# A change to a kernel

A Trainium2 kernel in raw Bass. Each change is traced through the code before it is run; then its result is given, and at the end why.

## The inputs

From the reference program:

~~~python
kernel_name = 'mk_adaln_ffn_d2_seqx_r2_8f540e'
~~~

The reference program's inputs, by name, type and shape:

~~~text
x: float32 [4, 1024, 1024]
fside_BxSxS_0: float32 [4, 1024, 1024]
cond_512: float32 [4, 256]
L0_cond_w: float32 [1024]
L0_cond_u: float32 [1024]
L0_ffn_weight: float32 [1024, 1024]
L0_ffn_scale_weight: float32 [1024]
L0_ffn_bias: float32 [1024]
L1_cond_w: float32 [1024]
L1_cond_u: float32 [1024]
L1_ffn_norm_w: float32 [1024]
L1_ffn_router_w: float32 [32, 1024]
L1_ffn_w1: float32 [32, 1024, 1024]
L1_ffn_w2: float32 [32, 512, 1024]
L1_ffn_sg: float32 [1024, 1024]
L1_ffn_su: float32 [1024, 1024]
L1_ffn_sd: float32 [1024, 1024]
~~~

## The kernel

This version passes the check below. Parts that the changes do not touch are left out, as marked.

~~~python
import concourse.bass as bass
from concourse import mybir
from contextlib import ExitStack
import numpy as np
BATCH, SEQ, CH, COND = 4, 1024, 1024, 256
EXPERTS, TOPK, INNER = 32, 4, 512
SHARED = 1024
P = 128
CB = CH // P
TOK = BATCH * SEQ
TT = TOK // P
BLOCKS = BATCH * CB
HALF = SEQ // 2
# ... lines 14 to 16 left out
FILLS_PER_UNIT = 8
UNITS_PER_HALF = BLOCKS // HALVES
STEPS = FILLS_PER_UNIT * UNITS_PER_HALF
ROUTED_TILES = TOK * TOPK // P + EXPERTS
LIST_TILES = ROUTED_TILES + 2
CAPACITY = TOK // P
COLUMNS = EXPERTS * CAPACITY
PUTS = 4
EARLY = TT - HT
GROUPS = 6
GC = CB * 2 * INNER // 4
HC = GC // 2
# ... lines 29 to 40 stand in the diff
D_AT = {step_d(o): o for o in range(CB)}
def adaln_moe(nc, x_t, side_t, cond, w_all, u_all, lin_sb, norm_w, router_t, shared_w, expert_w, out):
    f32, f32r, bf16 = mybir.dt.float32, mybir.dt.float32r, mybir.dt.bfloat16
    i32, u32 = mybir.dt.int32, mybir.dt.uint32
    ALU, ACT, AX = mybir.AluOpType, mybir.ActivationFunctionType, mybir.AxisListType
    ds = bass.ds
    ratio_dram = nc.dram_tensor("ratio_dram", (BLOCKS * P, SEQ), f32).ap()
    gated_dram = nc.dram_tensor("gated_dram", (BLOCKS * P, SEQ), f32).ap()
    rows_dram = nc.dram_tensor("rows_dram", (TOK + P, CH), f32).ap()
    slots_dram = nc.dram_tensor("slots_dram", (P * COLUMNS, 2), i32).ap()
    split_dram = nc.dram_tensor("split_dram", (STEPS * 2 * P, PIECE), i32).ap()
    ctx = ExitStack()
    with ctx:
        def sb(name, cols, dt=f32):
            return ctx.enter_context(nc.sbuf_tensor(name, [P, cols], dt))
        def sem(name):
            return ctx.enter_context(nc.semaphore(name))
        OP = CB * HALF
        with nc.sbuf_tensor("plain", [P, 6 * OP + 2 * SLOTS * PIECE], f32) as plain:
            plain = plain[:, :]
        halves = sb("halves", 6 * OP + 2 * SLOTS * PIECE, f32r)
# ... lines 62 to 68 left out
        split_part = lambda m, part: split_w[m].rearrange("p (j w c) -> p w j c", j=2, w=2)[:, part]
        C1 = [plain[:, 2 * OP + o * HALF:2 * OP + (o + 1) * HALF] for o in range(CB)]
        ZROWS = plain[:, 0:OP].rearrange("p (t c) -> p t c", t=HT)
        EW = GROUPS * GC
        whi, wlo = ([halves[:, (2 * q + part) * GC:(2 * q + part + 1) * GC] for q in range(GROUPS)] for part in range(2))
        xhi, xlo = halves[:, 2 * EW:2 * EW + 1024], halves[:, 2 * EW + 1024:2 * EW + 2048]
        ahi, alo = halves[:, 2 * EW + 2048:2 * EW + 2560], halves[:, 2 * EW + 2560:2 * EW + 3072]
        SCAN = 8 * SEQ
        part0 = SCAN + OP
        work = sb("work", part0 + 11 * HALF)
        K, X, EK, EKV, W, F, G, N = (work[:, i * SEQ:(i + 1) * SEQ] for i in range(8))
        side_of, x_of = (K, X), (X, K)
# ... lines 81 to 87 stand in the diff
        act = work[:, EW + 2048:EW + 2560]
        slots = work[:, part0 + 7 * HALF:part0 + 11 * HALF].bitcast(i32)
        cols = R[:, 0:LIST_TILES].bitcast(i32)
        no_slots = plain[:, 0:2 * COLUMNS].bitcast(i32)
        RESET, LG, CAND, INCL, SPARE = K, X, EK, F, G
        HOT = [b.bitcast(bf16)[:, i * SEQ:(i + 1) * SEQ] for b in (EKV, W) for i in range(2)]
        chosen = N[:, 0:512].bitcast(bf16)
# ... lines 95 to 99 left out
        acc = sb("acc", TT * EXPERTS)
# ... lines 101 to 105 left out
        decay = sb("decay", 2 * BLOCKS)
        uu = sb("uu", 2 * BLOCKS)
        open_part, past, edge, cap, low = (sb(name, 2 * BLOCKS) for name in ("open_part", "past", "edge", "cap", "low"))
        edge_in = sb("edge_in", 2)
        ww = sb("ww", 2 * CB)
        lsb = sb("lsb", 2 * CB)
        nrm = sb("nrm", CB)
        rw = sb("rw", CB * EXPERTS)
        ident = sb("ident", P)
        ones = sb("ones", P)
        before = sb("before", P, bf16)
        allb = sb("allb", P, bf16)
        tf = sb("tf", BATCH)
        half_tf = sb("half_tf", BATCH)
        neg_gain = sb("neg_gain", BLOCKS)
        cuts = sb("cuts", EXPERTS, i32)
        row_idx = sb("row_idx", 1, i32)
# ... lines 123 to 128 stand in the diff
        ps_cnt = ps[3]
        ps_h, ps_xt, ps_y = ps[0], ps[3], ps[2]
        ps_at = [ps[1][:, 0:256], ps[1][:, 512:768]]
        s = {}
        for name in (
            "k_in x_in ramp consts_in cond_in kc ek ekv euk h_fwd h_edge h_bwd h_all den g_ln g_inv nf n_edge nb "
            "wv_done num newton1 newton2 sig_steps sig_x gated gated_raw ratio ratio_out gated_out "
            "split_hi split_lo split_pe chunk product read_out c_hi c_lo sig1_steps sig1 c1 z sq z_hi z_lo res "
            "z_tr logits sums z_copy z_out mean r_ln r_exp newton_r r_set l_copy l_tr l_acc silu_steps silu_sig "
            "a_hi_s a_lo_s o_tr o_copy o_out prep prep_act masks rt rt_act rt_mask rt_pe cnt_copy "
# ... lines 139 to 141 left out
        ).split():
            s[name] = sem(name)
        ONE_AHEAD = (
            "o_tr o_copy o_out gated w_lo num ratio ratio_out gated_out a_tr w1_read w2_read act_done x_lo y_lo y_hi"
        ).split()
        piece_sem = [[sem(f"piece_in{i}_{j}") for j in range(2)] for i in range(SLOTS)]
        raw_sem = [sem(f"raw_in{m}") for m in range(4)]
# ... lines 149 to 155 stand in the diff
            eng.sem_inc(s["apart"], 1)
        def wait(eng, name, value):
            if not (isinstance(value, int) and value <= 0):
                eng.wait_ge(s[name], value)
        def arrived(h, k):
            return (h * (STEPS // SLOTS) + (k // SLOTS + 1)) * 16
        def cl_arrived(h, c):
# ... lines 163 to 165 left out
        def before_all(h):
            return isinstance(h, int) and h < 0
        def final(h, which=HALVES - 1):
            return isinstance(h, int) and h == which
        def number(step, first):
            return L_AT[step] if first and step < 2 * CB else step - CB
        def products(h, first):
            return [(i, number(i, first)) for i in range(STEPS) if not (first and i in D_AT)]
        def x_added(h, o, first):
            return h * STEPS + (number(step_l(o), first) + 1)
        def summed(h, o):
            return (h + 1) * STEPS + ((o if final(h) else step_d(o)) - CB + 1)
        def scaled_gate(h, j):
            return h * STEPS + (CB + 2 * j + 1)
# ... lines 180 to 185 left out
        staged = lambda q, part: stage[:, q * GC + part.start:q * GC + part.stop]
        def expert_loop(eng, opening, head, tile, close):
# ... lines 188 to 194 left out
            with eng.Fori(1, EXPERTS) as e:
                first = eng.value_load(cuts[0:1, ds(e - 1, 1)], min_val=0, max_val=ROUTED_TILES - 2) + 2
                end = eng.value_load(cuts[0:1, ds(e, 1)], min_val=1, max_val=ROUTED_TILES - 2) + 2
                head(first, e)
                with eng.If(first + 1 < end):
                    with eng.Fori(first + 1, end) as g:
                        tile(g, e)
            close(eng.value_load(cuts[0:1, EXPERTS - 1:EXPERTS], min_val=1, max_val=ROUTED_TILES - 2) + 1)
        def with_halves(eng, unit, fill, tail, alone, weights=lambda: None):
# ... lines 204 to 208 left out
            def last_alone(i):
                fill(-1, STEPS - FILLS_PER_UNIT + i, first=False, prev=False, next_=True)
# ... lines 211 to 214 left out
            for q in range(UNITS_PER_HALF):
                unit(2 * UNITS_PER_HALF + q, q % 2, lambda i: fill(0, q * FILLS_PER_UNIT + i, first=True, prev=False, next_=True))
            with eng.Fori(1, HALVES - 2) as h:
                for q in range(UNITS_PER_HALF):
                    unit(h * UNITS_PER_HALF + (2 * UNITS_PER_HALF + q), q % 2,
                         lambda i: fill(h, q * FILLS_PER_UNIT + i, first=False, prev=True, next_=True))
            for h in range(HALVES - 2, HALVES):
                for i in range(STEPS):
                    fill(h, i, first=False, prev=True, next_=h < HALVES - 1)
            tail()
        @block.sync
        def _(sp):
            for name in ONE_AHEAD:
                sp.sem_inc(s[name], 1)
            for done in split_sem:
                sp.sem_inc(done, 1)
            sp.sem_inc(s["split_pe"], 4)
            sp.sem_inc(s["split_lo"], 2)
            sp.dma_start(ww[:, :], w_all).then_inc(s["cond_in"], 16)
            sp.dma_start(work[:, 0:BATCH * COND], cond.to_broadcast([P, BATCH * COND])).then_inc(s["cond_in"], 16)
            for dst, src in ((uu, u_all), (lsb, lin_sb), (nrm, norm_w), (rw, router_t)):
                sp.dma_start(dst[:, :], src).then_inc(s["consts_in"], 16)
            def load_piece(h, k, step):
                for j in range(2):
                    wait(sp, "chunk" if j == 0 else "product", h * STEPS + (k - SLOTS + 1))
                    sp.dma_start(piece[k % SLOTS][j].bitcast(i32), split_dram[(2 * step + j) * P:(2 * step + j + 1) * P, :])\
                        .then_inc(piece_sem[k % SLOTS][j], 16)
            first_half = [(k, i) for i, k in products(0, True)]
            def next_piece(h, k, first, next_):
                ahead = k + AHEAD
                if ahead < STEPS - CB:
                    load_piece(h, ahead, dict(first_half)[ahead] if first else ahead + CB)
                else:
                    load_piece(h, ahead, ahead - (STEPS - CB) if next_ else step_d(ahead - (STEPS - CB)))
            def load_cl(h, c):
                rows, cols = half_rows(h, c)
                if c < 2:
                    wait(sp, "c1", (h - 1) * CB + (CB - 2 + c + 1))
                else:
                    wait(sp, "c_lo", h * CB + (c - 1))
                sp.wait_ge(s["gated_out"], ((h // 2) * CB + (c + 1)) * 16 + 1)
                sp.dma_start(RL[c % 2], gated_dram[rows, cols]).then_inc(rl_sem[c % 2], 16)
            def load_rl(h, o):
                rows, cols = half_rows(h, o)
                if o < 2:
                    sp.wait_ge(s["c_lo"], h * CB + (CB - 2 + o + 1))
                else:
                    sp.wait_ge(s["c1"], h * CB + (o - 1))
                if o == 0:
                    sp.wait_ge(s["ratio_out"], (h // 2 + 1) * CB * 16 + 1)
# ... lines 265 to 282 stand in the diff
                if final(h, HALVES - 2) and i == 2:
# ... lines 284 to 290 stand in the diff
                sp.dma_start(rows_dram[ds(h * HALF, HALF), :].rearrange("(t p) c -> p t c", p=P), ZROWS).then_inc(s["z_out"], 16)
            def store_zeros():
                sp.wait_ge(s["zero_set"], 1)
                sp.dma_start(rows_dram[TOK:TOK + P, :], SPARE).then_inc(s["zero_out"], 16)
            def store_out(h, o):
                sp.wait_ge(s["o_copy"], h * CB + (o + 2))
                to = out[ds(h * HALF, HALF), o * P:(o + 1) * P].rearrange("(t p) c -> p t c", p=P)
                sp.dma_start(to, RS.rearrange("p (t c) -> p t c", c=P)).then_inc(s["o_out"], 16)
# ... lines 299 to 301 left out
            def load_group(j, q):
                sp.dma_start(stage[:, q * GC:(q + 1) * GC], expert_w[(j * GROUPS + q) * P:(j * GROUPS + q + 1) * P, :])\
                    .then_inc(w_in[q], 16)
            def tail():
                sp.wait_ge(s["cols_set"], 1)
                for o in range(CB):
                    if o + AHEAD < CB:
                        load_piece(HALVES, o + AHEAD - CB, step_d(o + AHEAD))
# ... lines 310 to 313 left out
                sp.wait_ge(s["read_out"], HALVES * STEPS)
# ... lines 315 to 317 left out
            def load_raw(u, m):
                sp.wait_ge(s["split_pe"], u * 4 + (m + 1))
                sp.dma_start(raw_w[m], shared_w[ds((u * 4 + m) * P, P), :]).then_inc(raw_sem[m], 16)
# ... lines 321 to 329 left out
            def weights():
                for m in range(4):
                    sp.wait_ge(split_sem[m], 8 * 16 + 1)
                for k, i in first_half[:AHEAD]:
                    load_piece(0, k, i)
            sp.wait_ge(s["prep"], 1)
            sp.dma_start(K, side_t[0:P, :]).then_inc(s["k_in"], 16)
            sp.wait_ge(s["gated"], 1)
            sp.dma_start(X, x_t[0:P, :]).then_inc(s["x_in"], 16)
            for m in range(4):
                load_raw(0, m)
            with_halves(sp, unit, fill, tail, alone, weights)
            def load_weights(j):
                for q in range(GROUPS):
                    sp.wait_ge(s["w_lo"], (j - 1) * PIECES + (2 * q + 3 if q < 4 else q + 6))
                    sp.dma_start(stage[:, q * GC:(q + 1) * GC],
                                 expert_w[ds((j * GROUPS + q) * P, P), :]).then_inc(w_in[q], 16)
            load_weights(1)
            with sp.Fori(2, EXPERTS) as j:
                load_weights(j)
        @block.gpsimd
        def _(pool):
            pool.memset(ident[:, :], 0.0).then_inc(s["masks"], 1)
# ... lines 353 to 365 stand in the diff
            pool.memset(no_slots, 0).then_inc(s["fill_set"], 1)
            pool.wait_ge(s["fill_set"], 1)
            pool.iota(no_slots.rearrange("p (c w) -> p c w", w=2)[:, :, 0], pattern=[[0, COLUMNS]],
                      base=TOK, channel_multiplier=1).then_inc(s["fill_set"], 1)
            pool.wait_ge(s["fill_set"], 2)
            pool.dma_start(slots_dram.rearrange("(p c) w -> p (c w)", p=P), no_slots).then_inc(s["fill_out"], 16)
            def gather_rows(g):
                at = pool.value_load(cols[0:1, ds(g, 1)], min_val=0, max_val=COLUMNS - 1)
# ... lines 374 to 380 left out
            def add_rows(g):
# ... lines 382 to 387 left out
                pool.indirect_dma_start(out[:, :], bass.IndirectOffsetOnAxis(add_idx[:, :].bitcast(u32), 0),
                                        y, None, compute_op=ALU.add).then_inc(s["y_out"], 16)
# ... lines 390 to 398 left out
            def clip(u, par):
                pool.wait_ge(s["k_in"], (u + 1) * 16)
                wait(pool, "h_fwd", u * 2)
                wait(pool, "ekv", u)
# ... lines 403 to 424 left out
            pool.wait_ge(s["res"], HALVES * CB)
# ... lines 426 to 445 left out
        def _(sc):
# ... lines 447 to 451 left out
            sc.activation(ww[:, :], ww[:, :], ACT.Exp, scale=-1.0).then_inc(s["prep_act"], 1)
            def sigmoid(place, src, steps, n, out_sem, bias=0.0):
                sc.activation(place, src, ACT.Exp, scale=-1.0, bias=bias).then_inc(s[steps], 1)
                sc.wait_ge(s[steps], n * 2 + 1)
                sc.activation(place, place, ACT.Ln, bias=ones[:, 0:1]).then_inc(s[steps], 1)
                sc.wait_ge(s[steps], n * 2 + 2)
                sc.activation(place, place, ACT.Exp, scale=-1.0).then_inc(s[out_sem], 1)
# ... lines 459 to 464 left out
            def load_x(u, par):
                sc.wait_ge(s["wv_done"], 2 * u)
                sc.dma_start(x_of[par], x_t[ds(u % BLOCKS * P, P), :]).then_inc(s["x_in"], 16)
            def unit(u, par, fill):
                fill(0)
                def edges(l):
# ... lines 471 to 473 left out
                    sc.activation(edge_in[:, 0:1], F[:, SEQ - 1:SEQ], ACT.Copy, scale=edge[:, at]).then_inc(s["h_edge"], 1)
                    sc.wait_ge(s["nf"], u * 2 + l + 1)
                    apart(sc)
                    sc.activation(edge_in[:, 1:2], G[:, SEQ - 1:SEQ], ACT.Copy, scale=edge[:, at]).then_inc(s["n_edge"], 1)
                def euk(l):
# ... lines 479 to 483 left out
                    sc.activation(W, side_of[par], ACT.Exp, bias=uu[:, ds(u + l * BLOCKS, 1)]).then_inc(s["euk"], 1)
                def inverse(l):
# ... lines 486 to 490 left out
                    sc.activation(N, F, ACT.Ln).then_inc(s["g_ln"], 1)
# ... lines 492 to 494 left out
                    sc.activation(N, N, ACT.Exp, scale=-1.0).then_inc(s["g_inv"], 1)
# ... lines 496 to 498 left out
                sigmoid(x_of[par], x_of[par], "sig_steps", u, "sig_x")
# ... lines 500 to 534 left out
            def silu(h, j):
                k = CB + 2 * j
                sc.wait_ge(s["product"], h * STEPS + (k + 1))
                wait(sc, "read_out", h * STEPS + k)
                sigmoid(SG, bank(k % 4), "silu_steps", h * CB + j, "silu_sig")
            def act_hi(h, j):
                sc.wait_ge(s["read_out"], scaled_gate(h, j) + 1)
                if j == 0:
                    wait(sc, "product", h * STEPS + CB)
# ... lines 544 to 547 left out
                sc.activation(RS, OUT_BANK, ACT.Copy).then_inc(s["o_copy"], 1)
            def rows_copy(h, o):
                sc.wait_ge(s["z_tr"], h * CB + (o + 1))
                sc.activation(ZROWS[:, :, o * P:(o + 1) * P], Z_BANK.rearrange("p (t c) -> p t c", t=HT), ACT.Copy)\
                    .then_inc(s["z_copy"], 1)
            def fill(h, i, first, prev, next_):
                if prev and i == 0:
# ... lines 555 to 561 stand in the diff
                            wait(sc, "sums", h * CB + o)
                            sc.activation(SQ, C1[o], ACT.Square).then_inc(s["sq"], 1)
                    for o in range(CB):
# ... lines 565 to 579 stand in the diff
                        rows_copy(h, CB - 1)
                        sc.wait_ge(s["logits"], (h + 1) * CB)
                        sc.wait_ge(s["z_lo"], h * CB + (CB - 1))
                        sc.activation(Z0[0:EXPERTS, :], LOGIT_BANK[0:EXPERTS, :], ACT.Copy).then_inc(s["l_copy"], 1)
                    for j in range(CB):
                        if i == step_g(j) + 1:
                            silu(h, j)
                    for j in range(CB - 1):
                        if i == step_g(j) + 2:
# ... lines 589 to 595 stand in the diff
                            if c == 0 and before_all(h):
                                sc.wait_ge(s["fill_out"], 16)
                            sc.activation(chi[:, c * HALF:(c + 1) * HALF], RL[c % 2], ACT.Copy).then_inc(s["c_hi"], 1)
                if final(h, HALVES - 2) and i == 2 * CB + 6:
                    weigh_choices(0, EARLY, 1)
                if final(h) and i == 2 * CB + 5:
                    weigh_choices(EARLY, TT, 3)
# ... lines 603 to 606 left out
            def tail():
                act_hi(HALVES - 1, CB - 1)
                sc.wait_ge(s["z_out"], 16 * HALVES)
                for o in range(CB):
                    if o == 4:
                        sc.wait_ge(s["product"], HALVES * STEPS - CB)
# ... lines 613 to 618 left out
                sc.wait_ge(s["product"], HALVES * STEPS)
                for q in range(4, GROUPS):
                    split_part_hi(0, q, parts(q)[0])
            def split_x(g, after=True):
                if after:
                    sc.wait_ge(s["w1_read"], (g - 1) * 4 + 5)
                sc.wait_ge(s["x_tr"], g + 1)
                sc.activation(xhi, ps_xt[:, :], ACT.Copy).then_inc(s["x_hi"], 1)
            def split_part_hi(j, q, part):
# ... lines 628 to 634 stand in the diff
            sc.wait_ge(s["prep"], PREP + 3)
            sc.activation(past[:, :], open_part[:, :], ACT.Ln).then_inc(s["prep_act"], 1)
            sc.wait_ge(s["prep"], PREP + 8)
            side_exp(0)
            with_halves(sc, unit, fill, tail, alone)
            def split_weights(j, q, g):
                sc.wait_ge(s["w1_read"] if q < 4 else s["w2_read"],
                           (g - 1) * 4 + (q + 2) if q < 4 else (g - 1) * 2 + (q - 2))
                for part in parts(q):
                    split_part_hi(j, q, part)
# ... lines 645 to 651 left out
            def weigh(g):
# ... lines 653 to 655 left out
                sc.activation(y[:, 0:512], ps_y[:, 0:512], ACT.Copy, scale=gain_of(g)).then_inc(s["y_hi"], 1)
# ... lines 657 to 681 left out
        def _(ve):
# ... lines 683 to 686 left out
            ve.tensor_scalar(half_tf[:, :], tf[:, :], 0.5, 0.5, ALU.mult, ALU.add).then_inc(s["prep"], 1)
            for b in range(BATCH):
                ve.tensor_scalar(neg_gain[:, b * CB:(b + 1) * CB], tf[:, b:b + 1].to_broadcast([P, CB]), -0.2, -0.8,
                                 ALU.mult, ALU.add).then_inc(s["prep"], 1)
# ... lines 691 to 697 left out
            ve.tensor_scalar(open_part[:, :], decay[:, :], -1.0, 1.0, ALU.mult, ALU.add).then_inc(s["prep"], 1)
            ve.wait_ge(s["prep"], PREP + 1)
            ve.scalar_tensor_tensor(open_part[:, :], decay[:, :], 1.0, open_part[:, :], ALU.add, ALU.mult).then_inc(s["prep"], 1)
# ... lines 701 to 712 left out
            def unit(u, par, fill):
# ... lines 714 to 717 left out
                for l in range(2):
# ... lines 719 to 721 left out
                    ve.tensor_tensor_scan(F, d, EK, 0.0, ALU.mult, ALU.add).then_inc(s["h_fwd"], 1)
                    if l == 0:
                        ve.wait_ge(s["ekv"], u + 1)
                    ve.tensor_tensor_scan(G, d, EKV, 0.0, ALU.mult, ALU.add).then_inc(s["nf"], 1)
                    ve.wait_ge(s["h_fwd"], n + 1)
                    ve.wait_ge(s["h_edge"], n + 1)
                    ve.tensor_tensor_scan(F[:, ::-1], d, F[:, ::-1], edge_in[:, 0:1], ALU.mult, ALU.add).then_inc(s["h_bwd"], 1)
# ... lines 729 to 731 left out
                    ve.scalar_tensor_tensor(F, W, cap[:, at], F, ALU.min, ALU.add).then_inc(s["h_all"], 1)
# ... lines 733 to 737 left out
                    ve.tensor_tensor_scan(G[:, ::-1], d, G[:, ::-1], edge_in[:, 1:2], ALU.mult, ALU.add).then_inc(s["nb"], 1)
# ... lines 739 to 741 left out
                    ve.tensor_tensor(G, G, W, ALU.add).then_inc(s["num"], 1)
# ... lines 743 to 769 left out
            def rank(t0, t1, choices):
                n, at = t1 - t0, tiles_of(t0, t1)
                logits, cand = LG[:, at], CAND[:, at]
                by_t = lambda a: a.rearrange("p (t o) -> p t o", o=1).to_broadcast([P, n, EXPERTS])
                if choices[0] == 0:
                    done(ve.tensor_copy(te(logits), acc3[:, t0:t1, :]))
                for k in choices:
                    top, mark, hot = tops[:, k * TT + t0:k * TT + t1], marks[:, k * TT + t0:k * TT + t1], HOT[k][:, at]
                    done(ve.reduce_max(top, te(logits), axis=AX.X))
                    done(ve.tensor_tensor(te(cand), te(logits), by_t(top), ALU.is_equal))
# ... lines 780 to 782 left out
                    done(ve.scalar_tensor_tensor(logits, hot, -1e30, logits, ALU.mult, ALU.add))
            def rank_start():
# ... lines 785 to 787 left out
                done(ve.tensor_scalar(rev, rampf, -1.0, float(EXPERTS), ALU.mult, ALU.add))
# ... lines 789 to 792 left out
            def rank_end(t0, t1):
# ... lines 794 to 798 left out
                done(ve.tensor_tensor(chosen[:, at], HOT[0][:, at], HOT[1][:, at], ALU.add))
                done(ve.tensor_tensor(chosen[:, at], chosen[:, at], HOT[2][:, at], ALU.add))
                ve.tensor_tensor(chosen[:, at], chosen[:, at], HOT[3][:, at], ALU.add).then_inc(s["rt_mask"], 1)
# ... lines 802 to 810 left out
            def count_before(t0, t1, phase):
# ... lines 812 to 817 left out
                done(ve.tensor_tensor_scan(INCL[:, at], RESET[:, at], LG[:, at], 0.0, ALU.mult, ALU.add))
# ... lines 819 to 822 left out
                else:
                    done(ve.tensor_tensor(needed, base, totals, ALU.add))
            def place_start(t0, t1, phase):
                n, at = t1 - t0, tiles_of(t0, t1)
                ve.wait_ge(s["rt_pe"], 2 * phase + 2)
                done(ve.tensor_tensor(te(CAND[:, at]), te(ps_cnt[:, 0:n * EXPERTS]),
                                      LG[:, at].rearrange("p (e t) -> p t e", t=n), ALU.add))
                if phase:
                    done(ve.tensor_tensor(te(CAND[:, at]), te(CAND[:, at]), per_e(base, n), ALU.add))
# ... lines 832 to 835 left out
            def place_end(t0, t1):
# ... lines 837 to 839 left out
                done(ve.tensor_scalar(column, choice, 1.0 / P, -(P - 1) / (2.0 * P), ALU.mult, ALU.add))
                done(ve.tensor_scalar(column, column, 12582912.0, None, ALU.add))
                done(ve.tensor_scalar(column, column, -12582912.0, None, ALU.add))
                done(ve.tensor_scalar(choice, choice, float(COLUMNS), float(COLUMNS), ALU.mult, ALU.add))
                done(ve.scalar_tensor_tensor(choice, column, 1.0 - P * COLUMNS, choice, ALU.mult, ALU.add))
                done(ve.scalar_tensor_tensor(choice, marks3[:, :, t0:t1], -float(CAPACITY), choice, ALU.mult, ALU.add))
                ve.tensor_copy(where.rearrange("p (t k) -> p t k", k=TOPK)[:, t0:t1, :],
                               choice.rearrange("p k t -> p t k")).then_inc(s["entry_ready"], 1)
            def set_bounds():
# ... lines 849 to 856 left out
                done(ve.tensor_tensor_scan(ends, rampf, small, 0.0, ALU.mult, ALU.add))
                done(ve.tensor_tensor(opens, ends, small, ALU.subtract))
                done(ve.tensor_scalar(ends, ends, -2.0, None, ALU.add))
# ... lines 860 to 867 left out
            def list_pair():
                done(ve.tensor_scalar(pair[:, P + 1:P + EXPERTS], small[:, 0:EXPERTS - 1], -1.0, float(CAPACITY), ALU.mult, ALU.add))
# ... lines 870 to 875 left out
            def list_end():
                ve.wait_ge(s["rt_pe"], 6)
                done(ve.tensor_tensor(rampg, ps_cnt[:, 512:512 + LIST_TILES], rampg, ALU.add))
                done(ve.tensor_scalar(rampg, rampg, float(COLUMNS - 1), None, ALU.min))
                ve.tensor_copy(cols, rampg).then_inc(s["cols_set"], 1)
# ... lines 881 to 930 left out
            def await_product(h, k):
                ve.wait_ge(s["product"], h * STEPS + (k + 1))
            def gated_up(h, j):
# ... lines 934 to 937 left out
                ve.tensor_tensor(T, bank(k % 4), SG, ALU.mult).then_inc(s["read_out"], 1)
                ve.wait_ge(s["read_out"], scaled_gate(h, j))
                await_product(h, k + 1)
                wait(ve, "a_lo_s", h * CB + j)
                if j == 0:
                    ve.wait_ge(s["o_tr"], h * CB + 1)
                ve.tensor_tensor(OV, bank((k + 1) % 4), T, ALU.mult).then_inc(s["read_out"], 1)
            def split_act_lo(h, j):
                ve.wait_ge(s["a_hi_s"], h * CB + (j + 1))
                part = slice(j * HALF, (j + 1) * HALF)
                ve.tensor_tensor(alo_s[:, part], OV, ahi_s[:, part].bitcast(f32), ALU.subtract).then_inc(s["a_lo_s"], 1)
            def split_z_lo(h, o):
                ve.wait_ge(s["z_hi"], h * CB + (o + 1))
                part = slice(o * HALF, (o + 1) * HALF)
                ve.tensor_tensor(zlo[:, part], Z[o % 2], zhi[:, part].bitcast(f32), ALU.subtract).then_inc(s["z_lo"], 1)
            def split_c_lo(h, c):
                ve.wait_ge(s["c_hi"], h * CB + (c + 1))
                part = slice(c * HALF, (c + 1) * HALF)
                ve.tensor_tensor(clo[:, part], RL[c % 2], chi[:, part].bitcast(f32), ALU.subtract).then_inc(s["c_lo"], 1)
            def down(h, o, k, hk):
                await_product(hk, k)
                if o == 0:
                    ve.wait_ge(s["a_lo_s"], (h + 1) * CB)
# ... lines 961 to 967 stand in the diff
                ve.wait_ge(s["mean"], h + 1)
                steps = h * 2
                ve.scalar_tensor_tensor(SG, R, -0.5, R, ALU.mult, ALU.mult).then_inc(s["newton_r"], 1)
                ve.wait_ge(s["newton_r"], steps + 1)
                ve.tensor_tensor(SG, SG, SQ, ALU.mult).then_inc(s["newton_r"], 1)
# ... lines 973 to 994 stand in the diff
                            ve.wait_ge(rl_sem[o % 2], rl_arrived(h, o))
                            ve.tensor_tensor(C1[o], SG, RL[o % 2], ALU.mult).then_inc(s["c1"], 1)
                        if prev and i == step_d(o) + 1:
                            down(h - 1, o, number(step_d(o), False), h)
# ... lines 999 to 1006 stand in the diff
                        if i == step_d(o) + 1:
# ... lines 1008 to 1017 stand in the diff
                                       Z_BANK.rearrange("p (t e) -> p t e", t=HT)[:, :, 0:EXPERTS]).then_inc(s["l_acc"], 1)
                    for j in range(CB - 1):
                        if i == step_g(j) + 2:
                            gated_up(h, j)
                        if i == step_g(j) + 3:
# ... lines 1023 to 1029 stand in the diff
                    ve.wait_ge(s["ek"], BLOCKS + 1)
                    ve.wait_ge(s["x_in"], 16 * (BLOCKS + 1))
                if final(h, HALVES - 2):
                    route_early(i)
                if final(h):
                    route_last(i)
            def tail():
# ... lines 1037 to 1042 left out
                    down(HALVES - 1, o, o - CB, HALVES)
                for q in range(4, GROUPS):
                    split_part_lo(0, q, 0)
            def split_part_lo(j, q, i):
                part = parts(q)[i]
                ve.wait_ge(s["w_hi"], j * PIECES + (2 * q + i + 1 if q < 4 else q + 5))
                ve.tensor_tensor(wlo[q][:, part], staged(q, part), whi[q][:, part].bitcast(f32), ALU.subtract).then_inc(s["w_lo"], 1)
# ... lines 1050 to 1056 stand in the diff
                    split_part_lo(j, q, i)
            def gate_up(g, a):
                ve.wait_ge(s["silu_done"], g * 2 + a + 1)
                part = act[:, a * 256:a * 256 + 256]
                ve.tensor_tensor(part, ps_h[:, a * 512 + 256:a * 512 + 512], part, ALU.mult).then_inc(s["act_done"], 1)
            def split_act(g, a):
                ve.wait_ge(s["a_hi"], g * 2 + a + 1)
# ... lines 1064 to 1085 left out
                split_weights(j, 4)
                split_weights(j, 5)
            def close(g):
                weigh(g - 1)
                split_act(g, 0)
                split_act(g, 1)
                weigh(g)
# ... lines 1093 to 1099 stand in the diff
                    pe.wait_ge(s["split_hi"], u * 4 + (m + 1))
                    pe.wait_ge(s["split_lo"], u * 4 + (m + 1))
                    for j in range(2):
                        part = slice(j * HALF, (j + 1) * HALF)
                        pe.matmul(ps[m % 2][:, part], ident[:, :], raw_w[m][:, part], start=True, stop=False)
                        last = pe.matmul(ps[m % 2][:, part], neg_ident,
                                         split_w[m][:, 2 * j * HALF:(2 * j + 1) * HALF].bitcast(f32), start=False, stop=True)
                    last.then_inc(s["split_pe"], 1)
            pe.wait_ge(s["split_lo"], 2 * UNITS_PER_HALF * 4 + 2)
            def product(h, k, hi, lo, ready, at):
                wait(pe, "read_out", h * STEPS + (k - 3))
                for j in range(2):
                    pe.wait_ge(piece_sem[k % SLOTS][j], arrived(h, k))
                    chunk = piece[k % SLOTS][j]
                    for c in range(CB // 2 * j, CB // 2 * (j + 1)):
                        if ready:
                            pe.wait_ge(s[ready], at + (c + 1))
                        part = slice(c * HALF, (c + 1) * HALF)
                        col = c % (CB // 2) * P
                        w_hi, w_lo = chunk[:, col:col + P], chunk[:, HALF + col:HALF + col + P]
                        for w, op in ((w_hi, hi), (w_hi, lo), (w_lo, hi)):
                            last = pe.matmul(bank(k % 4), w, op[:, part],
                                             start=(c == 0 and w is w_hi and op is hi), stop=(c == CB - 1 and w is w_lo))
                    last.then_inc(s["chunk" if j == 0 else "product"], 1)
            def square_sums(h, o):
                pe.wait_ge(s["sq"], h * CB + (o + 1))
                if o == 0:
                    wait(pe, "mean", h)
                    if final(h):
                        pe.wait_ge(s["entry_ready"], 1)
                pe.matmul(SUM_BANK, ones[:, :], SQ, start=(o == 0), stop=(o == CB - 1)).then_inc(s["sums"], 1)
            def by_token(h, o):
                pe.wait_ge(s["z"], h * CB + (o + 1))
                wait(pe, "z_copy", h * CB + o)
                if o == 0:
                    wait(pe, "l_acc", h)
                    wait(pe, "l_copy", h)
                for t in range(HT):
                    last = pe.transpose(Z_BANK[:, t * P:(t + 1) * P], Z[o % 2][:, t * P:(t + 1) * P], ident[:, :])
                last.then_inc(s["z_tr"], 1)
                pe.matmul(LOGIT_BANK[0:EXPERTS, :], rw[:, o * EXPERTS:(o + 1) * EXPERTS], Z[o % 2], start=(o == 0), stop=(o == CB - 1))\
                    .then_inc(s["logits"], 1)
            def logits_by_token(h):
                pe.wait_ge(s["l_copy"], h + 1)
                pe.wait_ge(s["z_copy"], h * CB + CB)
                for t in range(HT):
                    last = pe.transpose(Z_BANK[:, t * P:(t + 1) * P], Z0[:, t * P:(t + 1) * P], ident[:, :])
                last.then_inc(s["l_tr"], 1)
# ... lines 1148 to 1153 left out
            def count_chosen(t0, t1, phase, before_each):
                if before_each:
                    pe.wait_ge(s["cnt_copy"], phase + 1)
                else:
# ... lines 1158 to 1161 left out
                    pe.wait_ge(s["mean"], HALVES - 1 + phase)
# ... lines 1163 to 1182 left out
            def half(h, first):
                ks = dict(products(h, first))
                for i in range(STEPS):
                    if i in ks:
                        if i >= 2 * CB:
                            product(h, ks[i], zhi, zlo, "z_lo" if i == 2 * CB else None, h * CB)
                        elif i in L_AT:
                            product(h, ks[i], chi, clo, "c_lo" if i == 0 else None, h * CB)
# ... lines 1191 to 1199 stand in the diff
                            by_token(h, o)
                    if i == 2 * CB:
                        logits_by_token(h)
                    if final(h, HALVES - 2):
                        if i == 2 * CB + 6:
                            count_chosen(0, EARLY, 0, False)
                        if i == 2 * CB + 9:
# ... lines 1207 to 1228 left out
            def transpose_act(g, a):
                pe.wait_ge(s["act_done"], g * 2 + a + 2)
                wait(pe, "a_lo", (g - 1) * 2 + a + 1)
# ... lines 1232 to 1286 left out
            pe.wait_ge(s["read_out"], HALVES * STEPS)
            pe.wait_ge(s["o_copy"], HALVES * CB + 1)
            expert_loop(pe, opening, head, tile, close)
def kernel(x, fside_BxSxS_0, cond_512, L0_cond_w, L0_cond_u, L0_ffn_weight, L0_ffn_scale_weight, L0_ffn_bias,
# ... lines 1291 to 1295 left out
    by_partition = lambda v: a(v).reshape(CB, P).T
    blocks = lambda v: np.ascontiguousarray(a(v).transpose(0, 2, 1)).reshape(BLOCKS * P, SEQ)
    w1 = a(L1_ffn_w1).reshape(-1, 2, 4, P, 2, 2, 256).transpose(0, 5, 1, 3, 2, 4, 6).reshape(-1, 4, P, GC)
    w2 = a(L1_ffn_w2).reshape(-1, 2, 2, P, CH).transpose(0, 1, 3, 2, 4).reshape(-1, 2, P, GC)
    pieces = lambda v: v.reshape(CB, P, CB, P).transpose(2, 1, 0, 3).reshape(CB, P, PIECE)
    lin, gate, up, down = pieces(a(L0_ffn_weight).T), pieces(a(L1_ffn_sg)), pieces(a(L1_ffn_su)), pieces(a(L1_ffn_sd))
    steps = {}
    for o in range(CB):
        steps[step_l(o)], steps[step_d(o)], steps[step_g(o)], steps[step_g(o) + 1] = lin[o], down[o], gate[o], up[o]
    shared_w = np.stack([steps[i] for i in range(STEPS)]).reshape(STEPS * P, PIECE)
    expert_w = np.concatenate([w1, w2], 1).reshape(-1, GC)
    arrays = {
        "x_t": blocks(x),
# ... lines 1309 to 1321 left out
    out = nc.dram_tensor("out", (TOK + P, CH), mybir.dt.float32, kind="ExternalOutput").ap()
    adaln_moe(nc, *ins, out)
    r = run_bass_kernel_spmd(nc, [arrays], core_ids=[0])
    return r.results[0]["out"][:TOK].reshape(BATCH, SEQ, CH)
~~~

## The check

Each version is built for the chip and then run in the instruction-level simulator with its race detector on. The run must end, and the outputs must be finite and agree with the reference within bounds. A version can fail by a data race, a semaphore race, a deadlock, NaN or inf, wrong values, a read of memory that it has not written, or a refusal by the build. The simulator fills memory that was never written with NaN and refuses most reads of bytes that still belong to an earlier tile. The race detector takes semaphore waits and drains, with what follows from them, as order. Queue order serves between TensorE's matmuls and transposes, except in the row-tile case below; on another engine it does not order a compute instruction's write after an earlier compute instruction's read, whatever the distance. It also counts as data races, when nothing orders them, two engines on one PSUM bank and 32-partition quadrant, reads included; two matmuls from different row tiles of one tiling mode into one bank and quadrant; and two Pool instructions in which different Q7 cores both read or both write the same 16 partitions, the cores being counted from each operand's start partition. A wait on an engine's compute instruction covers its earlier compute instructions. Most reads of SBUF or PSUM bytes last written under another tensor's name are refused, padding included.

## Change 1, to the kernel above

~~~diff
--- before.py
+++ after.py
@@ -29,12 +29,32 @@
 PIECES = 10
 SLOTS = 4
 AHEAD = SLOTS - 1
+STEP_L = (0, 1, 2, 4, 6, 8, 10, 11)
+STEP_D = (3, 5, 7, 9, 12, 13, 14, 15)
+TURN_AT = (5, 7, 9, 11, 13, 14, 15, 17)
+COPY_AT = (6, 8, 10, 12, 14, 15, 17, 18)
+SQUARE_AT = (3, 4, 5, 7, 9, 11, 13, 13)
+SUM_AT = (5, 5, 6, 8, 10, 12, 13, 14)
+R_AT = 2 * CB - 1
 def step_l(o):
-    return 0 if o == 0 else 2 * o - 1
+    return STEP_L[o]
+def step_d(o):
+    return STEP_D[o]
 def square_step(o):
-    return step_l(o) + 3 if o < CB - 1 else 2 * CB - 1
-def step_d(o):
-    return 2 * o + 2 if o < CB - 1 else 2 * CB - 1
+    return SQUARE_AT[o]
+def sum_step(o):
+    return SUM_AT[o]
+def turn_step(o):
+    return TURN_AT[o]
+def copy_step(o):
+    return COPY_AT[o]
+def store_step(o):
+    return COPY_AT[o] + 1
+C_LOAD = (22, 22, 23, 24, 25, 26, 27, 29)
+C_HIGH = (23, 24, 25, 26, 27, 28, 29, 30)
+C_LOW = (24, 25, 26, 27, 28, 29, 30, 31)
+C_LOAD_ALONE = (24, 24, 25, 26, 27, 28, 29, 30)
+C_ALONE = (24, 25, 26, 27, 28, 29, 30, 31)
 def step_g(j):
     return 2 * CB + 2 * j
 L_AT = {step_l(o): o for o in range(CB)}
@@ -81,7 +101,7 @@
         RES = work[:, SCAN:part0]
         neg_ident = RES[:, 0:P]
         Z0, Z1, SQ, RS, OV, R, SG, XL0, XL1, RL0, RL1 = (work[:, part0 + i * HALF:part0 + (i + 1) * HALF] for i in range(11))
-        XL, RL, Z, T = [XL0, XL1], [RL0, RL1], [Z0, Z1], SQ
+        XL, RL, Z, T = [Z0, Z1, XL0, XL1], [RL0, RL1], [Z0, Z1], SQ
         stage = work[:, 0:EW]
         hx = work[:, EW:EW + 1024]
         y = work[:, EW + 1024:EW + 2048]
@@ -123,6 +143,7 @@
         add_idx = sb("add_idx", 1, i32)
         ramp = sb("ramp", EXPERTS, i32)
         lsb_neg = sb("lsb_neg", CB)
+        eps = sb("eps", 1)
         ps = [ctx.enter_context(nc.psum_tensor(f"ps{i}", [P, 1024], f32)) for i in range(4)]
         bank = lambda i: ps[i // 2][:, (i % 2) * 512:(i % 2) * 512 + 512]
         Z_BANK, OUT_BANK, SUM_BANK, LOGIT_BANK = (bank(i) for i in range(4, 8))
@@ -149,7 +170,7 @@
         split_sem = [sem(f"split_out{m}") for m in range(4)]
         rl_sem = [sem(f"rl_in{i}") for i in range(2)]
         put_sem = [sem(f"put_out{i}") for i in range(PUTS)]
-        xl_sem = [sem(f"xl_in{i}") for i in range(2)]
+        xl_sem = [sem(f"xl_in{i}") for i in range(4)]
         w_in = [sem(f"w_in{q}") for q in range(GROUPS)]
         block = ctx.enter_context(nc.Block())
         def apart(eng):
@@ -265,18 +286,21 @@
                 sp.dma_start(RL[o % 2], ratio_dram[rows, cols]).then_inc(rl_sem[o % 2], 16)
             def load_xl(h, o):
                 rows, cols = half_rows(h, o)
-                wait(sp, "res", h * CB + (o - 1))
-                sp.dma_start(XL[o % 2], x_t[rows, cols]).then_inc(xl_sem[o % 2], 16)
+                if o < 2:
+                    wait(sp, "l_tr", h)
+                else:
+                    wait(sp, "res", h * CB + (o - 3))
+                sp.dma_start(XL[o % 4], x_t[rows, cols]).then_inc(xl_sem[o % 4], 16)
             def fill(h, i, first, prev, next_):
                 if not before_all(h) and any(i == a for a, _ in products(h, first)):
                     next_piece(h, number(i, first), first, next_)
                 if not before_all(h):
                     for o in range(CB):
-                        if i == step_l(o):
+                        if i == (step_d(o - 4) + 1 if o >= 4 else o // 2):
                             load_xl(h, o)
-                        if i == step_l(o):
+                        if i == (step_l(o - 2) + 2 if o >= 2 else o):
                             load_rl(h, o)
-                        if prev and i == step_d(o) + 4:
+                        if prev and i == store_step(o):
                             store_out(h - 1, o)
                     if i == 2 * CB + 2:
                         store_rows(h)
@@ -284,7 +308,7 @@
                     store_zeros()
                 if next_:
                     for c in range(CB):
-                        if i == STEPS - CB + max(c - 1, 0):
+                        if i == (C_LOAD_ALONE if before_all(h) else C_LOAD)[c]:
                             load_cl(h + 1, c)
             def store_rows(h):
                 sp.wait_ge(s["z_copy"], h * CB + CB)
@@ -353,13 +377,14 @@
             pool.memset(allb[:, :], 1.0).then_inc(s["masks"], 1)
             pool.memset(before[:, :], 1.0).then_inc(s["masks"], 1)
             pool.memset(ones[:, :], 1.0).then_inc(s["masks"], 1)
-            pool.wait_ge(s["masks"], 4)
+            pool.memset(eps[:, :], 1e-6).then_inc(s["masks"], 1)
+            pool.wait_ge(s["masks"], 5)
             pool.affine_select(out=ident[:, :], in_=ident[:, :], compare_op=ALU.not_equal, fill=1.0,
                                base=0, pattern=[[-1, P]], channel_multiplier=1).then_inc(s["masks"], 1)
             pool.affine_select(out=before[:, :], in_=before[:, :], compare_op=ALU.is_gt, fill=0.0,
                                base=0, pattern=[[1, P]], channel_multiplier=-1).then_inc(s["masks"], 1)
             pool.memset(neg_ident, 0.0).then_inc(s["masks"], 1)
-            pool.wait_ge(s["masks"], 7)
+            pool.wait_ge(s["masks"], 8)
             pool.affine_select(out=neg_ident, in_=neg_ident, compare_op=ALU.not_equal, fill=-1.0,
                                base=0, pattern=[[-1, P]], channel_multiplier=1).then_inc(s["masks"], 1)
             pool.iota(ramp[:, :], pattern=[[1, EXPERTS]], base=0, channel_multiplier=0).then_inc(s["ramp"], 1)
@@ -555,7 +580,7 @@
                     act_hi(h - 1, CB - 1)
                 if not before_all(h):
                     for o in range(CB):
-                        if prev and i == step_d(o) + 3:
+                        if prev and i == copy_step(o):
                             out_copy(h - 1, o)
                         if i == square_step(o):
                             sc.wait_ge(s["c1"], h * CB + (o + 1))
@@ -565,15 +590,16 @@
                         if i == step_l(o) + 1:
                             sc.wait_ge(s["read_out"], x_added(h, o, first))
                             wait(sc, "c1", h * CB + o)
-                            sigmoid(SG, XL[o % 2], "sig1_steps", h * CB + o, "sig1", bias=lsb_neg[:, o:o + 1])
-                    if i == 2 * CB:
-                        sc.wait_ge(s["mean"], h + 1)
-                        sc.activation(R, SQ, ACT.Ln).then_inc(s["r_ln"], 1)
+                            sigmoid(SG, XL[o % 4], "sig1_steps", h * CB + o, "sig1", bias=lsb_neg[:, o:o + 1])
+                    if i == R_AT:
+                        sc.wait_ge(s["sums"], h * CB + CB)
+                        sc.activation(R, SUM_BANK, ACT.Ln, bias=eps[:, :], scale=1.0 / CH).then_inc(s["r_ln"], 1)
                         sc.wait_ge(s["r_ln"], h + 1)
                         sc.activation(R, R, ACT.Exp, scale=-0.5).then_inc(s["r_exp"], 1)
+                    if i == 2 * CB:
                         for o in range(CB):
                             sc.wait_ge(s["z"], h * CB + (o + 1))
-                            sc.wait_ge(s["res"], h * CB + CB)
+                            sc.wait_ge(s["res"], h * CB + (o + 1))
                             sc.activation(zhi[:, o * HALF:(o + 1) * HALF], Z[o % 2], ACT.Copy).then_inc(s["z_hi"], 1)
                             if o:
                                 rows_copy(h, o - 1)
@@ -589,7 +615,7 @@
                             act_hi(h, j)
                 if next_:
                     for c in range(CB):
-                        if i == STEPS - CB + c:
+                        if i == (C_ALONE if before_all(h) else C_HIGH)[c]:
                             sc.wait_ge(rl_sem[c % 2], cl_arrived(h + 1, c))
                             if c == 0 and not before_all(h):
                                 sc.wait_ge(s["z_out"], (h + 1) * 16)
@@ -628,7 +654,7 @@
                 sc.wait_ge(w_in[q], (j + 1) * 16)
                 sc.activation(whi[q][:, part], staged(q, part), ACT.Copy).then_inc(s["w_hi"], 1)
             sc.wait_ge(s["consts_in"], 64)
-            sc.wait_ge(s["masks"], 4)
+            sc.wait_ge(s["masks"], 5)
             sc.activation(lsb_neg[:, :], lsb[:, CB:2 * CB], ACT.Copy, scale=-1.0).then_inc(s["prep_act"], 1)
             sc.wait_ge(s["prep_act"], 4)
             sc.preload_act_table_set("natural_log_exp_and_others")
@@ -961,7 +987,7 @@
                 ve.wait_ge(s["o_tr"], h * CB + (o + 1))
                 ve.wait_ge(s["res"], h * CB + (o + 1))
                 ve.tensor_tensor(OV, bank(k % 4), RES[:, o * HALF:(o + 1) * HALF], ALU.add).then_inc(s["read_out"], 1)
-            def normalize(h):
+            def root(h):
                 ve.wait_ge(s["sums"], h * CB + CB)
                 ve.tensor_scalar(SQ, SUM_BANK, 1.0 / CH, 1e-6, ALU.mult, ALU.add).then_inc(s["mean"], 1)
                 ve.wait_ge(s["r_exp"], h + 1)
@@ -973,22 +999,25 @@
                 ve.wait_ge(s["newton_r"], steps + 2)
                 ve.scalar_tensor_tensor(R, SG, 1.5, R, ALU.add, ALU.mult).then_inc(s["r_set"], 1)
                 ve.wait_ge(s["r_set"], h + 1)
-                for o in range(CB):
-                    if o < 2:
-                        wait(ve, "l_tr", h)
-                    else:
-                        ve.wait_ge(s["z_lo"], h * CB + (o - 1))
-                        ve.wait_ge(s["logits"], h * CB + (o - 1))
-                    ve.scalar_tensor_tensor(Z[o % 2], C1[o], nrm[:, o:o + 1], R, ALU.mult, ALU.mult).then_inc(s["z"], 1)
-                    if o:
-                        split_z_lo(h, o - 1)
-                split_z_lo(h, CB - 1)
+            def normalize(h, o):
+                if o < 2:
+                    wait(ve, "l_tr", h)
+                else:
+                    ve.wait_ge(s["z_lo"], h * CB + (o - 1))
+                    ve.wait_ge(s["logits"], h * CB + (o - 1))
+                ve.scalar_tensor_tensor(Z[o % 2], C1[o], nrm[:, o:o + 1], R, ALU.mult, ALU.mult).then_inc(s["z"], 1)
+                if o:
+                    split_z_lo(h, o - 1)
             def fill(h, i, first, prev, next_):
                 if prev and i == 0:
                     gated_up(h - 1, CB - 1)
                 if prev and i == 1:
                     split_act_lo(h - 1, CB - 1)
                 if not before_all(h):
+                    if i == 2 * CB:
+                        root(h)
+                        normalize(h, 0)
+                        normalize(h, 1)
                     for o in range(CB):
                         if i == step_l(o) + 2:
                             ve.wait_ge(s["sig1"], h * CB + (o + 1))
@@ -999,8 +1028,8 @@
                         if i == step_l(o) + 1:
                             k = number(step_l(o), first)
                             await_product(h, k)
-                            ve.wait_ge(xl_sem[o % 2], (h * (CB // 2) + (o // 2 + 1)) * 16)
-                            ve.scalar_tensor_tensor(XL[o % 2], bank(k % 4), lsb[:, o:o + 1], XL[o % 2], ALU.mult, ALU.add)\
+                            ve.wait_ge(xl_sem[o % 4], (h * (CB // 4) + (o // 4 + 1)) * 16)
+                            ve.scalar_tensor_tensor(XL[o % 4], bank(k % 4), lsb[:, o:o + 1], XL[o % 4], ALU.mult, ALU.add)\
                                 .then_inc(s["read_out"], 1)
                     for o in range(CB):
                         part = slice(o * HALF, (o + 1) * HALF)
@@ -1008,10 +1037,12 @@
                             if prev:
                                 ve.wait_ge(s["read_out"], summed(h - 1, o))
                             ve.wait_ge(s["c1"], h * CB + (o + 1))
-                            ve.scalar_tensor_tensor(RES[:, part], XL[o % 2], lsb[:, CB + o:CB + o + 1], C1[o],
+                            ve.scalar_tensor_tensor(RES[:, part], XL[o % 4], lsb[:, CB + o:CB + o + 1], C1[o],
                                                     ALU.add, ALU.add).then_inc(s["res"], 1)
                     if i == 2 * CB:
-                        normalize(h)
+                        for o in range(2, CB):
+                            normalize(h, o)
+                        split_z_lo(h, CB - 1)
                     if i == 2 * CB + 2:
                         ve.wait_ge(s["l_tr"], h + 1)
                         ve.tensor_copy(acc[:, ds(h * (HT * EXPERTS), HT * EXPERTS)].rearrange("p (t e) -> p t e", t=HT),
@@ -1023,7 +1054,7 @@
                             split_act_lo(h, j)
                 if next_:
                     for c in range(CB):
-                        if i == STEPS - CB + c:
+                        if i == (C_ALONE if before_all(h) else C_LOW)[c]:
                             split_c_lo(h + 1, c)
                 if final(h, HALVES - 2) and i == 0:
                     ve.memset(SPARE, 0.0).then_inc(s["zero_set"], 1)
@@ -1050,7 +1081,7 @@
             def split_x(g):
                 ve.wait_ge(s["x_hi"], g + 1)
                 ve.tensor_tensor(xlo, ps_xt[:, :], xhi.bitcast(f32), ALU.subtract).then_inc(s["x_lo"], 1)
-            ve.wait_ge(s["masks"], 8)
+            ve.wait_ge(s["masks"], 9)
             with_halves(ve, unit, fill, tail, lambda u, i: None)
             def split_weights(j, q):
                 for i in range(len(parts(q))):
@@ -1093,7 +1124,7 @@
             expert_loop(ve, opening, head, tile, close)
         @block.tensor
         def _(pe):
-            pe.wait_ge(s["masks"], 8)
+            pe.wait_ge(s["masks"], 9)
             pe.wait_ge(s["consts_in"], 64)
             with pe.Fori(0, 2 * UNITS_PER_HALF) as u:
                 for m in range(4):
@@ -1191,9 +1222,9 @@
                         else:
                             product(h, ks[i], ahi_s, alo_s, "a_lo_s" if D_AT[i] == 0 else None, (h - 1) * CB)
                     for o in range(CB):
-                        if i == square_step(o):
+                        if i == sum_step(o):
                             square_sums(h, o)
-                        if not first and i == step_d(o) + (2 if o < CB - 2 else 1):
+                        if not first and i == turn_step(o):
                             out_by_token(h - 1, o)
                     if i == 2 * CB - 1:
                         for o in range(CB):
~~~

### Trace

1. Hunks, in order.
- Tables: new STEP_L, STEP_D, TURN_AT, COPY_AT, SQUARE_AT, SUM_AT, R_AT = 15 and C_* tables. They set the step at which each engine issues work.
- XL grows from 2 to 4 buffers: Z0, Z1, XL0, XL1. xl_sem grows to 4.
- New `eps` [P,1], with one more Pool memset. `masks` thresholds move from 4/7/8 to 5/8/9.
- SP: load_xl, load_rl, store_out and load_cl get new steps. load_xl gets new waits.
- ScalarE: out_copy and square steps move. The sigmoid takes `XL[o % 4]`. At step 15 `Ln` now reads SUM_BANK directly with bias eps. The z_hi wait on `res` becomes o+1. c_hi steps move.
- VectorE: normalize is split into root and normalize(h, o). root and z0, z1 go ahead of the step-16 down and RES work.
- PE: square_sums is issued at sum_step, out_by_token at turn_step.

2. Masks and eps. Pool issues four memsets and then eps, which gives 5. Two affine_selects and the neg_ident memset give 8, and the last affine_select gives 9. The waits 5, 8 and 9 match. ScalarE waits masks >= 5 before its loops, which covers the eps memset. `bias=eps[:, :]` is a [P,1] fp32 SBUF operand and is legal. Reading PSUM with ScalarE is legal too. This closes.

3. XL in four buffers. The loads per half on xl_sem[0] are o = 0 and 4, so the expected value is `(h * 2 + (o // 4 + 1)) * 16`: 16 and 32 for h=0, then 48 for h=1, o=0. That matches. For reuse, load_xl(h,4) waits `res` >= h*8+1, which is the RES of o=0, the last reader of XL[0]. For o=2 (XL0), the wait is res >= h*8-1, which is the previous half's o=6, the last user of index 2. For o=3, it is res >= h*8, the previous o=7. For o = 0 and 1 the wait is l_tr >= h, issued after the previous half's Z0 transposes. PE's earlier Z1 reads come before that. The z_lo and z_hi reads of Z1 are also earlier: the logits transpose waits for l_copy, which follows z_hi in ScalarE order and waits z_lo >= h*8+7. z_lo(7), which reads Z1, is the eighth, so l_copy does not cover it. Can load_xl(h+1, 1) overwrite Z1 while z_lo(7) reads it?

4. load_xl(h+1, 1) is issued at SP step 0 of the next half. By then SP has passed next_piece waits on `chunk` and `product` of the previous half near k = 27. Products from step 16 onward wait z_lo up to h*8+8 at their last c (`"z_lo" if i == 2 * CB`). So those increments imply that z_lo(7) has finished. This closes.

5. Z0 and Z1 against RES. VectorE now writes z0 and z1 at the head of step 16. RES of o runs at step_d(o)+1: 4, 6, 8, 10, 13, 14, 15, 16. The users of XL[0] and XL[1] are o = 4 and 5, at 13 and 14, before root. RES of o = 7 uses XL[3], which is XL1, and is not overwritten. For WAR between VectorE instructions, root's chain of waits follows, among them r_set, and the detector counts a wait as covering earlier instructions. The sigmoid of o=5 on ScalarE precedes r_exp, and root waits for that. This closes.

6. Does the new order deadlock? ScalarE step 4 squares o=1 and waits sums >= 1. PE gives that at step 5, after product 5, which waits read_out >= 2, met by VectorE steps 1 and 2. At step 13 ScalarE squares o=6 and then o=7. The second needs sums 7, issued by PE at 13, and c1 8, issued by VectorE at 13 (step_l(7)+2) after sig1 8 at ScalarE 12. At step 15 ScalarE waits for eight sums; the last is issued at PE 14. PE's by_token at 15 needs z, which needs r_exp and no later PE step. VectorE down(7) at step 16 waits o_tr h*8+8. With the one-ahead increment that is turn 6, issued at PE 15 before by_token. Turn 6 follows copy 5, which ScalarE issues at 15 before `if i == R_AT`. No cycle appears.

7. c staging. SP load_cl c=2 at 23 waits c_lo of c=0, which VectorE issues at 24. Pieces are three ahead, so products 23 and 24 have their data. No cycle there.

8. SUM_BANK, which is bank 6. It has three users.
- PE: `pe.matmul(SUM_BANK, ...).then_inc(s["sums"], 1)`.
- ScalarE at step 15: `sc.wait_ge(s["sums"], h * CB + CB)`, then `sc.activation(R, SUM_BANK, ACT.Ln, bias=eps[:, :], scale=1.0 / CH).then_inc(s["r_ln"], 1)`.
- VectorE at step 16, in root: `ve.wait_ge(s["sums"], h * CB + CB)`, then `ve.tensor_scalar(SQ, SUM_BANK, ...).then_inc(s["mean"], 1)`, and only after it `ve.wait_ge(s["r_exp"], h + 1)`.

Both readers cover all 128 partitions of one bank. Before the change ScalarE waited for `mean` and read SQ, so only VectorE touched the bank. Is there now any order between the two reads?

9. From ScalarE to VectorE: the first signal after the Ln read is r_ln or r_exp. VectorE waits r_exp only after its own read. For h=0 (first, no prev), VectorE's waits before root include sig1 up to 8, product and c1. sig1 8 is issued at ScalarE step 12, before the Ln. For prev halves, down(6) at VectorE step 15 waits o_tr for turn 5, issued at PE 14, behind copy 4 at ScalarE 14. That is also before the Ln. down(7) comes after root.

10. From VectorE to ScalarE: the Ln waits only sums = 8, which depends on sq 8 and c1 8, and VectorE raises c1 8 before its mean read. The removed `sc.wait_ge(s["mean"], h + 1)` was the link, and nothing replaces it. Step numbers 15 and 16 are only positions in separate instruction streams. Both engines are released by the same eighth `sums` increment, so the reads may even coincide. The Trainium skill's PSUM page says two engines on one bank and quadrant collide, reads against reads included. The check counts it likewise.

11. Other users of the bank. PE's next square sum waits mean and also sq of the next half, which follows the Ln on ScalarE, so the overwrite is ordered. SQ is written by root after all sums, so PE has finished reading it. Whether zhi shares bytes with ahi_s cannot be checked, as those declarations are left out; the relaxed `res` wait stays open there.

12. Weighing. Counts, buffer reuse and progress hold where they can be seen. The unordered pair of reads on SUM_BANK occurs already at h=0 and on every half, whatever the schedule, since no semaphore chain links them. A data race through a PSUM bank conflict is the expected first failure.

Verdict before the run: it fails with a data race (chance of passing: 4 in 100).

### Result

The version failed with a data race.

~~~text
PsumBankConflict: PSUM bank conflict (core 0): DVE READ(ps3) and the earlier Activation READ(ps3) both use PSUM bank 6, partitions 0-31, and nothing orders them: the earlier instruction is Activation instruction #322 and engine DVE is only synchronized with Activation instructions through #321.
Prior Instruction I-2954 : ACT Activation wait:S[sums]>=8 out=[dt.float32@work_set+14848:[[17920, 128], [1, 512]]] in=[dt.float32@ps3_set:[[1024, 128], [1, 512]], dt.float32@eps_set:[[1, 128], [1, 1]], 0.0009765625, 0] func=ActivationFunctionType.Ln  update:S[r_ln]++1
Current Instruction I-5332 : DVE TensorScalarPtr wait:S[sums]>=8 out=[dt.float32@work_set+13312:[[17920, 128], [1, 512]]] in=[dt.float32@ps3_set:[[1024, 128], [1, 512]], 0.0009765625, 0.000001] op0=AluOpType.mult reverse0=False op1=AluOpType.add reverse1=False apply_transpose=False is_tensor_scalar_addr=False is_scalar_tensor_tensor=False is_tensor_tensor_scan=False negate_second_output=False  update:S[mean]++1
~~~

## Trying a fix

Steps 8 to 10 found this fault. Activation instruction #322 is the `Ln` that raises `r_ln`, the DVE instruction is the `mean` read in `root`, and both wait only `sums` >= 8. VectorE reaches #321 at most. Making VectorE await `r_ln` before its read orders the pair and keeps the early `Ln`.

~~~diff
--- before.py
+++ after.py
@@ -990,4 +990,5 @@
             def root(h):
                 ve.wait_ge(s["sums"], h * CB + CB)
+                ve.wait_ge(s["r_ln"], h + 1)
                 ve.tensor_scalar(SQ, SUM_BANK, 1.0 / CH, 1e-6, ALU.mult, ALU.add).then_inc(s["mean"], 1)
                 ve.wait_ge(s["r_exp"], h + 1)
~~~

`r_ln` rises once per half, so h + 1 means that this half's `Ln` has left bank 6. The `Ln` needs only `sums`, which no step of `root` feeds, and `root` awaited `r_exp` soon after anyway, so no cycle arises. PE's later writes wait for `mean`, which now follows the `Ln`. The risk is a second fault hidden so far: the shared Z0 and Z1 buffers, the relaxed `res` wait over left-out declarations, or the new step tables. Chance of passing: 77 in 100.

The patched version passed the check.

The run confirms, in the simulator, that awaiting `r_ln` closes the fault and that nothing hidden behind it fails there; the patched version was not run on a chip. The patch cures the fault. It gives up only the possible overlap of the two bank reads and keeps the early `Ln`. The `sums` wait left in `root` is redundant, since `r_ln` implies it. Restoring ScalarE's `mean` wait before the `Ln` would be another place; it was not run, and it would hold the `Ln` until VectorE's read at the head of its step 16.

## Why change 1 failed

Two engines on one PSUM bank and quadrant must be ordered, reads included: the check and the Trainium skill's PSUM page say so. Before the change the Ln took SQ and never touched the bank.

A chip is exposed too. The page measured ScalarE and VectorE reads that overlap: `PSUM_COLLISION`, status 1004 and mostly wrong data. This kernel was not run on one, but the common release leaves overlap possible.

The trace in hindsight. Steps 8 to 10 decided it and name the exact pair; the message confirms h=0.

Step 8, "It has three users": bank 6 has more. `ps_cnt = ps[3]` begins there, and `place_start` reads `ps_cnt[:, 0:n * EXPERTS]`; `ps_xt` is `ps[3]` too. Step 11 does not weigh these users either; the patched version shows no fault from them in the simulator.

Step 9's list of VectorE's waits before `root` at h=0 is incomplete. It omits `xl_sem` and the waits of the `unit` code around the first half's fills, among them `ekv` and `h_edge`, which ScalarE raises in part. Much of that code is left out, so the message is what settles that no such wait covers the Ln. It does so for h=0 only; step 12's "on every half" is not shown.

Step 4, "near k = 27": by SP step 0 of the next half the `chunk` and `product` waits reach `h * STEPS + 24`, so k = 23. Also in step 4, "Products from step 16 onward wait z_lo": only the product of step 16 does (`"z_lo" if i == 2 * CB else None`). The closure survives both.

Step 6, "product 5, which waits read_out >= 2": with a previous half k is -3 and the value is `h * STEPS - 6`; the first half has no product at step 5.

Step 6's claim that turn 6 follows copy 5 rests on left-out lines. The patched version settles, for the simulator, the progress question and step 11's open `zhi` doubt.

To carry over. When an operand moves from an SBUF copy to the PSUM bank behind it, list every other engine that reads or writes that bank in the same 32-partition quadrants, and find an order between each pair of accesses; a shared wait on the producer gives none between two readers.
